# Attention value split moved to the Scalar and Pool engines, more tiles kept whole in later images, and a reordered per-image schedule with lagged probability copies

A Trainium2 kernel in raw Bass, reviewed for correctness before it was run.

## The reference

~~~python
import numpy as np
import jax
import jax.numpy as jnp
def _softmax(x, axis=-1):
    return jax.nn.softmax(x, axis=axis)
def _gelu(x):
    return jax.nn.gelu(x, approximate=True)
def _silu(x):
    return jax.nn.silu(x)
def _sigmoid(x):
    return jax.nn.sigmoid(x)
def _layernorm(x, axis=-1, eps=1e-05):
    m = jnp.mean(x, axis=axis, keepdims=True)
    v = jnp.var(x, axis=axis, keepdims=True)
    return (x - m) / jnp.sqrt(v + eps)
def _scatter_add(tgt, idx, src, axis=0):
    return tgt.at[idx].add(src)
def _segment_sum(src, seg, n):
    return jax.ops.segment_sum(src, seg, n)
kernel_name = 'mk_conv_seq_d2_conv_nchw256_r2_9fb0ec'
def setup_inputs(seed: int=0):
    np.random.seed(seed)
    _w = jnp.asarray
    def _rec_inputs():
        import jax
        import jax.numpy as jnp
        _gk = jax.random.key(seed)
        x = 7.22e-05 + 1 * jax.random.normal(jax.random.fold_in(_gk, 1), (8, 128, 32, 32), jnp.float32)
        return x
    x = _rec_inputs()
    def _L0_conv_setup():
        import jax, jax.numpy as jnp
        import numpy as np
        C = 128
        C_BAR = C // 8
        key = jax.random.key(seed)
        ks = jax.random.split(key, 8)
        B, H, W = (8, 32, 32)
        s = lambda fan_in: 1.0 / np.sqrt(fan_in)
        x = jax.random.normal(ks[0], (B, C, H, W), dtype=jnp.float32)
        Wf = jax.random.normal(ks[1], (C_BAR, C), dtype=jnp.float32) * s(C)
        bf = jax.random.normal(ks[2], (C_BAR,), dtype=jnp.float32) * 0.01
        Wg = jax.random.normal(ks[3], (C_BAR, C), dtype=jnp.float32) * s(C)
        bg = jax.random.normal(ks[4], (C_BAR,), dtype=jnp.float32) * 0.01
        Wh = jax.random.normal(ks[5], (C, C), dtype=jnp.float32) * s(C)
        bh = jax.random.normal(ks[6], (C,), dtype=jnp.float32) * 0.01
        gamma = jnp.full((1,), 0.5, dtype=jnp.float32)
        return {'x': x, 'Wf': Wf, 'bf': bf, 'Wg': Wg, 'bg': bg, 'Wh': Wh, 'bh': bh, 'gamma': gamma}
    _L0_conv_all = _L0_conv_setup()
    _L0_conv_in = {k: v for k, v in _L0_conv_all.items() if k in ('Wf', 'bf', 'Wg', 'bg', 'Wh', 'bh', 'gamma')}
    del _L0_conv_all
    def _L1_conv_setup():
        import jax, jax.numpy as jnp
        import numpy as np
        NUM_GROUPS = 32
        NUM_FEATURES = 128
        EPS = 1e-05
        key = jax.random.key(seed)
        x = jax.random.normal(key, (32, NUM_FEATURES, 32, 32), dtype=jnp.float32)
        gamma = jnp.ones((NUM_FEATURES,), jnp.float32)
        beta = jnp.zeros((NUM_FEATURES,), jnp.float32)
        return {'x': x, 'gamma': gamma, 'beta': beta}
    _L1_conv_all = _L1_conv_setup()
    _L1_conv_in = {k: v for k, v in _L1_conv_all.items() if k in ('gamma', 'beta')}
    del _L1_conv_all
    return {'x': x, 'L0_conv_Wf': _L0_conv_in['Wf'], 'L0_conv_bf': _L0_conv_in['bf'], 'L0_conv_Wg': _L0_conv_in['Wg'], 'L0_conv_bg': _L0_conv_in['bg'], 'L0_conv_Wh': _L0_conv_in['Wh'], 'L0_conv_bh': _L0_conv_in['bh'], 'L0_conv_gamma': _L0_conv_in['gamma'], 'L1_conv_gamma': _L1_conv_in['gamma'], 'L1_conv_beta': _L1_conv_in['beta']}
def reference(x, L0_conv_Wf, L0_conv_bf, L0_conv_Wg, L0_conv_bg, L0_conv_Wh, L0_conv_bh, L0_conv_gamma, L1_conv_gamma, L1_conv_beta):
    import jax
    import jax.numpy as jnp
    def _L0_conv_ref(x, Wf, bf, Wg, bg, Wh, bh, gamma):
        import jax, jax.numpy as jnp
        import numpy as np
        C = 128
        C_BAR = C // 8
        B, Cc, H, W = x.shape
        N = H * W
        xf = x.reshape(B, Cc, N)
        x_f = jnp.einsum('oc,bcn->bon', Wf, xf) + bf[None, :, None]
        x_g = jnp.einsum('oc,bcn->bon', Wg, xf) + bg[None, :, None]
        x_h = jnp.einsum('oc,bcn->bon', Wh, xf) + bh[None, :, None]
        s = jnp.einsum('bci,bcj->bij', x_f, x_g)
        beta = jax.nn.softmax(s, axis=-1)
        o = jnp.einsum('bci,bij->bcj', x_h, beta).reshape(B, Cc, H, W)
        return x + gamma[0] * o
    def _L1_conv_ref(x, gamma, beta):
        import jax, jax.numpy as jnp
        import numpy as np
        NUM_GROUPS = 32
        NUM_FEATURES = 128
        EPS = 1e-05
        B, C, H, W = x.shape
        k = NUM_FEATURES // NUM_GROUPS
        x_flat = x.reshape(B, C, H * W)
        nrm = jnp.linalg.norm(x_flat, axis=2, keepdims=True)
        x_n = x_flat / jnp.maximum(nrm, 1e-12)
        cos = jnp.einsum('bcn,bdn->cd', x_n, x_n) / B
        _, idx = jax.lax.top_k(-jnp.abs(cos).T, k)
        s = x.sum(axis=(2, 3))
        sq = (x * x).sum(axis=(2, 3))
        gs = s + s[:, idx[:, 1:]].sum(axis=-1)
        gsq = sq + sq[:, idx[:, 1:]].sum(axis=-1)
        N = k * H * W
        mean = gs / N
        var = gsq / N - mean * mean
        inv = jax.lax.rsqrt(var + EPS)
        x_hat = (x - mean[:, :, None, None]) * inv[:, :, None, None]
        return gamma[None, :, None, None] * x_hat + beta[None, :, None, None]
    def _gn(v, G=32, eps=1e-05):
        B_, C_, H_, W_ = v.shape
        g = v.reshape(B_, G, C_ // G, H_, W_)
        m = jnp.mean(g, axis=(2, 3, 4), keepdims=True)
        s = jnp.var(g, axis=(2, 3, 4), keepdims=True)
        return ((g - m) / jnp.sqrt(s + eps)).reshape(v.shape)
    def _ln_c(v, eps=1e-06):
        m = jnp.mean(v, axis=1, keepdims=True)
        s = jnp.var(v, axis=1, keepdims=True)
        return (v - m) / jnp.sqrt(s + eps)
    def _ln_t(v, eps=1e-05):
        m = jnp.mean(v, axis=-1, keepdims=True)
        s = jnp.var(v, axis=-1, keepdims=True)
        return (v - m) / jnp.sqrt(s + eps)
    def _to_tokens(v):
        B_, C_, H_, W_ = v.shape
        return v.reshape(B_, C_, H_ * W_).transpose(0, 2, 1)
    def _from_tokens(t, like):
        B_, C_, H_, W_ = like.shape
        return t.transpose(0, 2, 1).reshape(B_, C_, H_, W_)
    x = _L0_conv_ref(x, L0_conv_Wf, L0_conv_bf, L0_conv_Wg, L0_conv_bg, L0_conv_Wh, L0_conv_bh, L0_conv_gamma)
    x = _L1_conv_ref(x, L1_conv_gamma, L1_conv_beta)
    return x
_drawn_inputs = setup_inputs
def setup_inputs(seed=0):
    import zlib
    import numpy as np
    out = dict(_drawn_inputs(seed))
    spreads = {'L1_conv_gamma': (1.0, 0.2), 'L1_conv_beta': (0.0, 0.1)}
    factors = {'L0_conv_bf': 5.102, 'L0_conv_bg': 8.0, 'L0_conv_bh': 3.777}
    for name, (base, spread) in spreads.items():
        noise = np.random.default_rng([zlib.crc32(name.encode()), seed]).standard_normal(out[name].shape)
        drawn = base * np.exp(spread * noise) if base else spread * noise
        out[name] = jnp.asarray(drawn.astype(out[name].dtype))
    for name, factor in factors.items():
        out[name] = (out[name] * factor).astype(out[name].dtype)
    return out
~~~

## The kernel before

This version passed the check below.

~~~python
from contextlib import ExitStack
import numpy as np
import concourse.bass as bass
from concourse import mybir
F32 = mybir.dt.float32
F32R = mybir.dt.float32r
BF16 = mybir.dt.bfloat16
U32 = mybir.dt.uint32
ALU = mybir.AluOpType
ACT = mybir.ActivationFunctionType
AX_X = mybir.AxisListType.X
P = 128
BANK = 512
AHEAD = 4
SCALED = 2
PROBS = 6
PARTS = 5
PARTNERS = 3
NORM_FLOOR = 1e-12
GN_EPS = 1e-5
WARM_UPS = 8
WFG, BFG, NMASK, GAMMA, GNG, GNB, WHT = 0, 128, 129, 130, 131, 132, 133
BH, IDENT, IOTA, WIDE = WHT + 128, WHT + 256, WHT + 384, WHT + 512
WHOLE_FIRST = (0, 1, 2, 4)
WHOLE_LATER = ()
SCORED_FIRST = (3, 4, 6, 7, 9, 10, 11, 12)
def build(nc, x, wide, out):
    B, C, N = x.shape
    T = N // P
    H = N // BANK
    KP = 4 * 16
    TH = T // H
    L = B - 1
    TILES = T * B
    assert C == P and H == 2 and T == 8 and B >= 3
    def is_split(n):
        return n % T not in (WHOLE_FIRST if n < T else WHOLE_LATER)
    SPLIT_TILES = [n for n in range(TILES) if is_split(n)]
    WHOLE_TILES = [n for n in range(TILES) if not is_split(n)]
    split_at = {n: i for i, n in enumerate(SPLIT_TILES)}
    whole_at = {n: i for i, n in enumerate(WHOLE_TILES)}
    def scored_before(b, t):
        return min(SCORED_FIRST[t] if b == 0 else T * b + t + AHEAD + 1, TILES)
    def newly_scored(b, t):
        before = SCORED_FIRST[0] if b == 0 and t == 0 else scored_before(*divmod(T * b + t - 1, T))
        return range(before, scored_before(b, t))
    with ExitStack() as ctx:
        def sb(name, shape, dt=F32):
            return ctx.enter_context(nc.sbuf_tensor(name, shape, dt))
        def ps(name, shape):
            return ctx.enter_context(nc.psum_tensor(name, shape, F32))
        def sem(name):
            return ctx.enter_context(nc.semaphore(name))
        xy = sb("xy", [P, B, N])
        wd = sb("wd", [P, WIDE])
        warm = sb("warm", [P, BANK], BF16)
        low_bias = sb("low_bias", [P, 1])
        fg_neg = sb("fg_neg", [P, N], F32R)
        fg_parts = [sb(f"fg_parts{i}", [P, N], F32R) for i in range(2)]
        g_rows = [sb(f"g_rows{i}", [P, N], F32R) for i in range(2)]
        values = [sb(f"values{i}", [P, T, P]) for i in range(2)]
        probs = [sb(f"probs{i}", [P, N]) for i in range(PROBS)]
        vnorm = [sb(f"vnorm{i}", [P, P]) for i in range(T)]
        probs_high = [sb(f"probs_high{i}", [P, N], F32R) for i in range(PARTS)]
        probs_low = [sb(f"probs_low{i}", [P, N], F32R) for i in range(PARTS)]
        v_high = [sb(f"v_high{i}", [P, P], F32R) for i in range(T)]
        v_low = [sb(f"v_low{i}", [P, P], F32R) for i in range(T)]
        nmax = sb("nmax", [P, T])
        rsum = sb("rsum", [P, T])
        rinv = sb("rinv", [P, T])
        squares = sb("squares", [P, N])
        yT = sb("yT", [P, T, 2 * P], F32R)
        gram_high = sb("gram_high", [P, P])
        gram_rows = sb("gram_rows", [P, P])
        sums = sb("sums", [P, H, B])
        last_sq = sb("last_sq", [P, H])
        stats = sb("stats", [P, 2 * B])
        nsq = sb("nsq", [P, B])
        rnorm = sb("rnorm", [P, B])
        mhalf = sb("mhalf", [P, B])
        cos = sb("cos", [P, P])
        half_cos = sb("half_cos", [P, P])
        half_mean = sb("half_mean", [P, P])
        nabs = sb("nabs", [P, P])
        top = sb("top", [P, 8])
        top_at = sb("top_at", [P, 8], U32)
        partner = sb("partner", [P, PARTNERS, P], BF16)
        ident_b = sb("ident_b", [P, P], BF16)
        memberT = sb("memberT", [P, P])
        shares = sb("shares", [P, 2 * B])
        mean = sb("mean", [P, B])
        msq = sb("msq", [P, B])
        var = sb("var", [P, B])
        inv = sb("inv", [P, B])
        scl = sb("scl", [P, B])
        msc = sb("msc", [P, B])
        minv = sb("minv", [P, B])
        shf = sb("shf", [P, B])
        s_ps = [ps(f"s_ps{i}", [P, N]) for i in range(2)]
        o_ps = ps("o_ps", [P, N])
        w_ps = ps("w_ps", [P, N])
        head_in = [sem("head_in0"), sem("head_in1")]
        x_in = [None] + [sem(f"x_in{b}") for b in range(1, B)]
        table_in = sem("table_in")
        wfg_in = sem("wfg_in")
        const_in = sem("const_in")
        warm_set = sem("warm_set")
        halves_set = sem("halves_set")
        zeros_set = sem("zeros_set")
        bias_ready = sem("bias_ready")
        fg_proj = sem("fg_proj")
        neg_ready = sem("neg_ready")
        parts_ready = sem("parts_ready")
        g_head = sem("g_head")
        g_moved = [sem("g_moved0"), sem("g_moved1")]
        v_proj = sem("v_proj")
        v_ready = sem("v_ready")
        scores = sem("scores")
        max_ready = sem("max_ready")
        exp_done = sem("exp_done")
        rinv_ready = sem("rinv_ready")
        high_ready = sem("high_ready")
        low_ready = sem("low_ready")
        vh_ready = sem("vh_ready")
        vl_ready = sem("vl_ready")
        vn_ready = sem("vn_ready")
        first_half = sem("first_half")
        attended = sem("attended")
        y_ready = sem("y_ready")
        sq_ready = sem("sq_ready")
        sums_ready = sem("sums_ready")
        nsq_ready = sem("nsq_ready")
        rnorm_ready = sem("rnorm_ready")
        yT_made = sem("yT_made")
        yT_high = sem("yT_high")
        yT_ready = sem("yT_ready")
        gram_made = sem("gram_made")
        gram_half = sem("gram_half")
        gram_scaled = sem("gram_scaled")
        gram_turned = sem("gram_turned")
        gram_added = sem("gram_added")
        half_turned = sem("half_turned")
        tail = sem("tail")
        ident_ready = sem("ident_ready")
        partners_ready = sem("partners_ready")
        member_T = sem("member_T")
        memberT_ready = sem("memberT_ready")
        mom_made = sem("mom_made")
        var_ready = sem("var_ready")
        inv_ready = sem("inv_ready")
        scale_ready = sem("scale_ready")
        shift_ready = sem("shift_ready")
        v_out = sem("v_out")
        a_head = sem("a_head")
        a_out = sem("a_out")
        stored = sem("stored")
        ident = wd[:, IDENT:IDENT + P]
        halves = [slice(h * BANK, (h + 1) * BANK) for h in range(H)]
        f_rows, g_part_rows = slice(0, KP), slice(KP, P)
        ACT_IMAGES = [b for b in range(B) if b % 3 == 2]
        VEC_IMAGES = [b for b in range(1, B) if b % 3 != 2]
        GROUPS = [slice(0, 1), slice(1, 3), slice(3, B)]
        def shifts_for(b):
            return next(n for n, g in enumerate(GROUPS) if b < g.stop) + 1
        block = ctx.enter_context(nc.Block())
        @block.sync
        def _(sp):
            for h in range(H):
                sp.dma_start(xy[:, 0, halves[h]], x[0][:, halves[h]]).then_inc(head_in[h], 16)
            for b in range(1, B):
                if b == 2:
                    sp.wait_ge(const_in, 16)
                sp.dma_start(xy[:, b, :], x[b]).then_inc(x_in[b], 16)
            for b in range(1, B):
                for h in range(H):
                    sp.wait_ge(parts_ready, H * b + h + 1)
                    sp.dma_start(g_rows[b % 2][f_rows, halves[h]].bitcast(F32),
                                 fg_parts[b % 2][g_part_rows, halves[h]].bitcast(F32)).then_inc(g_moved[h], 16)
            sp.wait_ge(v_out, 1)
            sp.dma_start(out[0][:, halves[0]], xy[:, 0, halves[0]]).then_inc(stored, 16)
            sp.wait_ge(a_head, 1)
            sp.dma_start(out[0][:, halves[1]], xy[:, 0, halves[1]]).then_inc(stored, 16)
            for n, b in enumerate(VEC_IMAGES):
                sp.wait_ge(v_out, n + 2)
                sp.dma_start(out[b], xy[:, b, :]).then_inc(stored, 16)
            sp.wait_ge(stored, 16 * (B + 1))
        @block.gpsimd
        def _(pool):
            nc.gpsimd.memset(mhalf[:, :], -0.5).then_inc(halves_set, 1)
            pool.wait_ge(halves_set, 1)
            for i in range(2):
                nc.gpsimd.memset(g_rows[i][g_part_rows, :].bitcast(F32), 0.0).then_inc(zeros_set, 1)
            pool.wait_ge(zeros_set, 2)
            def low_part(n):
                i = split_at[n]
                pool.wait_ge(high_ready, i + 1)
                nc.gpsimd.tensor_tensor(probs_low[i % PARTS][:, :], probs[n % PROBS][:, :],
                                        probs_high[i % PARTS][:, :].bitcast(F32),
                                        ALU.subtract).then_inc(low_ready, 1)
            def invert_norm(b):
                if b < L:
                    pool.wait_ge(sq_ready, b + 1)
                    nc.gpsimd.tensor_scalar(nsq[:, b:b + 1], stats[:, b + B:b + B + 1], NORM_FLOOR ** 2, None,
                                            ALU.max).then_inc(nsq_ready, 1)
                else:
                    pool.wait_ge(sq_ready, L + 2)
                    nc.gpsimd.tensor_scalar(nsq[:, L:B], last_sq[:, 0:1], last_sq[:, 1:2], NORM_FLOOR ** 2,
                                            ALU.add, ALU.max).then_inc(nsq_ready, 1)
                pool.wait_ge(nsq_ready, b + 1)
                nc.gpsimd.tensor_tensor(rnorm[:, b:b + 1], nsq[:, b:b + 1], mhalf[:, 0:1],
                                        ALU.pow).then_inc(rnorm_ready, 1)
            for n in SPLIT_TILES:
                low_part(n)
                b, t = divmod(n, T)
                if b > 0 and t == 5:
                    invert_norm(b - 1)
            invert_norm(L)
            pool.wait_ge(table_in, 1)
            pool.wait_ge(var_ready, 1)
            for g in GROUPS:
                nc.gpsimd.tensor_tensor(inv[:, g], var[:, g], mhalf[:, g], ALU.pow).then_inc(inv_ready, 1)
        @block.scalar
        def _(act):
            act.dma_start(wd[:, 0:WHT], wide[:, 0:WHT]).then_inc(wfg_in, 16)
            act.dma_start(wd[:, WHT:WIDE], wide[:, WHT:WIDE]).then_inc(const_in, 16)
            act.wait_ge(halves_set, 1)
            nc.scalar.activation(inv[:, 0:1], mhalf[:, 0:1], ACT.Exp).then_inc(table_in, 1)
            def negate_high(b, h):
                act.wait_ge(fg_proj, H * b + h + 1)
                if b > 0:
                    act.wait_ge(parts_ready, H * (b - 1) + h + 1)
                nc.scalar.activation(fg_neg[:, halves[h]], w_ps[:, halves[h]], ACT.Identity,
                                     bias=low_bias[:, 0:1], scale=wd[:, NMASK:NMASK + 1]).then_inc(neg_ready, 1)
            def exp(n):
                act.wait_ge(max_ready, n + 1)
                if n >= PROBS:
                    act.wait_ge(attended, n - PROBS + 1)
                nc.scalar.activation(probs[n % PROBS][:, :], s_ps[n % 2][:, :], ACT.Exp,
                                     bias=nmax[:, n % T:n % T + 1],
                                     accum_out=rsum[:, n % T:n % T + 1]).then_inc(exp_done, 1)
            def high_part(n):
                i = split_at[n]
                act.wait_ge(exp_done, n + 1)
                if i >= PARTS:
                    act.wait_ge(attended, SPLIT_TILES[i - PARTS] + 1)
                nc.scalar.activation(probs_high[i % PARTS][:, :], probs[n % PROBS][:, :],
                                     ACT.Copy).then_inc(high_ready, 1)
            def scale_values(n):
                b, t = divmod(n, T)
                act.wait_ge(rinv_ready, n + 1)
                act.wait_ge(v_ready, H * b + t // TH + 1)
                if b > 0:
                    act.wait_ge(attended, n - T + 1)
                nc.scalar.activation(vnorm[t][:, :], values[b % 2][:, t, :], ACT.Copy,
                                     scale=rinv[:, t:t + 1]).then_inc(vn_ready, 1)
            act.wait_ge(wfg_in, 16)
            act.wait_ge(bias_ready, 1)
            for h in range(H):
                negate_high(0, h)
            exp(0)
            exp(1)
            scale_values(0)
            exp(2)
            scale_values(1)
            for b in range(B):
                for t in range(T):
                    if t < 2 and b < L:
                        negate_high(b + 1, t)
                    for n in newly_scored(b, t):
                        exp(n)
                        if is_split(n):
                            high_part(n)
                    n = T * b + t + SCALED
                    if n < TILES and not is_split(n):
                        scale_values(n)
                    if t == 0 and b > 0:
                        act.wait_ge(y_ready, H * b)
                        nc.scalar.activation(squares[:, :], xy[:, b - 1, :], ACT.Square,
                                             accum_out=stats[:, b - 1 + B:b + B]).then_inc(sq_ready, 1)
                    if t == 2 and b > 0:
                        act.wait_ge(yT_made, b)
                        nc.scalar.activation(yT[:, :, 0:P], w_ps[:, :].rearrange("p (t c) -> p t c", c=P),
                                             ACT.Copy).then_inc(yT_high, 1)
            def square(h):
                act.wait_ge(y_ready, H * L + 1 + h)
                nc.scalar.activation(squares[:, halves[h]], xy[:, L, halves[h]], ACT.Square,
                                     accum_out=last_sq[:, h:h + 1]).then_inc(sq_ready, 1)
            square(0)
            act.wait_ge(gram_made, L)
            for h in range(H):
                act.wait_ge(yT_made, L + 1 + h)
                nc.scalar.activation(yT[:, h * TH:(h + 1) * TH, 0:P],
                                     s_ps[h][:, halves[0]].rearrange("p (t c) -> p t c", c=P),
                                     ACT.Copy).then_inc(yT_high, 1)
            square(1)
            act.wait_ge(shift_ready, 1)
            nc.scalar.activation(xy[:, 0, halves[1]], xy[:, 0, halves[1]], ACT.Identity, bias=shf[:, 0:1],
                                 scale=scl[:, 0:1]).then_inc(a_head, 1)
            for n, b in enumerate(ACT_IMAGES):
                act.wait_ge(shift_ready, shifts_for(b))
                nc.scalar.activation(xy[:, b, :], xy[:, b, :], ACT.Identity, bias=shf[:, b:b + 1],
                                     scale=scl[:, b:b + 1]).then_inc(a_out, 1)
                act.wait_ge(a_out, n + 1)
                act.dma_start(out[b], xy[:, b, :]).then_inc(stored, 16)
        @block.vector
        def _(dve):
            def row_max(n):
                dve.wait_ge(scores, n + 1)
                nc.vector.reduce_max(nmax[:, n % T:n % T + 1], s_ps[n % 2][:, :], AX_X,
                                     negate=True).then_inc(max_ready, 1)
            def invert_sum(n):
                dve.wait_ge(exp_done, n + 1)
                nc.vector.reciprocal(rinv[:, n % T:n % T + 1], rsum[:, n % T:n % T + 1]).then_inc(rinv_ready, 1)
            def split_values(n):
                b, t = divmod(n, T)
                dve.wait_ge(rinv_ready, n + 1)
                dve.wait_ge(v_ready, H * b + t // TH + 1)
                nc.vector.tensor_scalar(v_high[t][:, :], values[b % 2][:, t, :], rinv[:, t:t + 1], None,
                                        ALU.mult).then_inc(vh_ready, 1)
                dve.wait_ge(vh_ready, split_at[n] + 1)
                nc.vector.scalar_tensor_tensor(v_low[t][:, :], values[b % 2][:, t, :], rinv[:, t:t + 1],
                                               v_high[t][:, :].bitcast(F32), ALU.mult,
                                               ALU.subtract).then_inc(vl_ready, 1)
            def parts(to, rows, h, done):
                nc.vector.scalar_tensor_tensor(to, w_ps[rows, halves[h]], wd[rows, BFG:BFG + 1],
                                               fg_neg[rows, halves[h]].bitcast(F32), ALU.add,
                                               ALU.add).then_inc(done, 1)
            def make_parts(b, h):
                dve.wait_ge(neg_ready, H * b + h + 1)
                parts(fg_parts[b % 2][:, halves[h]], slice(0, P), h, parts_ready)
            def add_value_bias(b, h, source):
                dve.wait_ge(v_proj, H * b + h + 1)
                bias = wd[:, BH:BH + P].rearrange("p (a c) -> p a c", a=1).to_broadcast([P, TH, P])
                nc.vector.tensor_tensor(values[b % 2][:, h * TH:(h + 1) * TH, :],
                                        source[:, halves[h]].rearrange("p (t c) -> p t c", c=P),
                                        bias, ALU.add).then_inc(v_ready, 1)
            def residual(b, h):
                nc.vector.scalar_tensor_tensor(xy[:, b, halves[h]], o_ps[:, halves[h]], wd[:, GAMMA:GAMMA + 1],
                                               xy[:, b, halves[h]], ALU.mult, ALU.add,
                                               accum_out=sums[:, h, b:b + 1]).then_inc(y_ready, 1)
            def low_part(tiles, source):
                nc.vector.tensor_tensor(yT[:, tiles, P:2 * P], source.rearrange("p (t c) -> p t c", c=P),
                                        yT[:, tiles, 0:P].bitcast(F32), ALU.subtract).then_inc(yT_ready, 1)
            def scale_gram(b, product):
                dve.wait_ge(gram_made, b + 1)
                dve.wait_ge(rnorm_ready, b + 1)
                nc.vector.tensor_scalar(gram_high[:, :], product[:, 0:P], rnorm[:, b:b + 1], 0.5,
                                        ALU.mult, ALU.mult).then_inc(gram_half, 1)
                dve.wait_ge(gram_half, b + 1)
                nc.vector.scalar_tensor_tensor(gram_rows[:, :], product[:, P:2 * P], rnorm[:, b:b + 1],
                                               gram_high[:, :], ALU.mult, ALU.add).then_inc(gram_scaled, 1)
            def add_gram(b, turned):
                dve.wait_ge(gram_turned, b + 1)
                dve.wait_ge(gram_added, b + 1)
                nc.vector.scalar_tensor_tensor(half_cos[:, :], turned, rnorm[:, b:b + 1], half_cos[:, :],
                                               ALU.mult, ALU.add).then_inc(gram_added, 1)
            nc.vector.memset(warm[:, :], 0.0).then_inc(warm_set, 1)
            nc.vector.memset(half_cos[:, :], 0.0).then_inc(gram_added, 1)
            dve.wait_ge(wfg_in, 16)
            nc.vector.tensor_tensor(low_bias[:, :], wd[:, BFG:BFG + 1], wd[:, NMASK:NMASK + 1],
                                    ALU.mult).then_inc(bias_ready, 1)
            for h in range(H):
                dve.wait_ge(neg_ready, h + 1)
                parts(g_rows[0][f_rows, halves[h]], g_part_rows, h, g_head)
                if h == 0:
                    make_parts(0, 0)
            dve.wait_ge(const_in, 16)
            add_value_bias(0, 0, o_ps)
            row_max(0)
            add_value_bias(0, 1, o_ps)
            row_max(1)
            invert_sum(0)
            make_parts(0, 1)
            row_max(2)
            invert_sum(1)
            nc.vector.tensor_copy(ident_b[:, :], ident).then_inc(ident_ready, 1)
            for b in range(B):
                for t in range(T):
                    if t == 0 and b > 0:
                        dve.wait_ge(attended, T * b)
                        for h in range(H):
                            residual(b - 1, h)
                    if t in (1, 2) and b < L:
                        make_parts(b + 1, t - 1)
                    if t in (5, 6) and b < L:
                        add_value_bias(b + 1, t - 5, w_ps)
                    for n in newly_scored(b, t):
                        row_max(n)
                    n = T * b + t + SCALED
                    if n < TILES:
                        invert_sum(n)
                        if is_split(n):
                            split_values(n)
                    if t == 0 and b > 1:
                        add_gram(b - 2, w_ps[:, BANK:BANK + P])
                    if t == 3 and b > 0:
                        dve.wait_ge(yT_high, b)
                        for h in range(H):
                            low_part(slice(h * TH, (h + 1) * TH), w_ps[:, halves[h]])
                    if t == 7 and b > 0:
                        scale_gram(b - 1, w_ps)
            for h in range(H):
                if h == 0:
                    dve.wait_ge(first_half, 1)
                else:
                    dve.wait_ge(attended, TILES)
                residual(L, h)
            add_gram(L - 1, w_ps[:, BANK:BANK + P])
            for h in range(H):
                dve.wait_ge(yT_high, L + 1 + h)
                low_part(slice(h * TH, (h + 1) * TH), s_ps[h][:, halves[0]])
            scale_gram(L, o_ps)
            dve.wait_ge(sq_ready, L + 2)
            nc.vector.tensor_tensor(stats[:, 2 * B - 1:2 * B], last_sq[:, 0:1], last_sq[:, 1:2],
                                    ALU.add).then_inc(sums_ready, 1)
            dve.wait_ge(y_ready, H * B)
            nc.vector.tensor_tensor(stats[:, 0:B], sums[:, 0, :], sums[:, 1, :], ALU.add).then_inc(sums_ready, 1)
            add_gram(L, o_ps[:, BANK:BANK + P])
            steps = [0]
            def step(instruction):
                steps[0] += 1
                instruction.then_inc(tail, 1)
                dve.wait_ge(tail, steps[0])
            dve.wait_ge(gram_added, B + 1)
            step(nc.vector.tensor_scalar(half_mean[:, :], half_cos[:, :], 1.0 / B, None, ALU.mult))
            dve.wait_ge(half_turned, 1)
            step(nc.vector.scalar_tensor_tensor(cos[:, :], s_ps[0][:, BANK:BANK + P], 1.0 / B, half_mean[:, :],
                                                ALU.mult, ALU.add))
            step(nc.vector.scalar_tensor_tensor(nabs[:, :], cos[:, :], -1.0, cos[:, :], ALU.mult, ALU.min))
            step(nc.vector.max(top[:, :], nabs[:, :]))
            step(nc.vector.max_index(top_at[:, :], top[:, :], nabs[:, :]))
            iota = wd[:, IOTA:IOTA + P].rearrange("p (a c) -> p a c", a=1).to_broadcast([P, PARTNERS, P])
            at = top_at[:, 1:PARTNERS + 1].rearrange("p (k a) -> p k a", a=1).to_broadcast([P, PARTNERS, P])
            nc.vector.tensor_tensor(partner[:, :, :], iota, at, ALU.is_equal).then_inc(partners_ready, 1)
            dve.wait_ge(sums_ready, 2)
            nc.vector.tensor_scalar(shares[:, :], stats[:, :], 1.0 / ((PARTNERS + 1) * N), None,
                                    ALU.mult).then_inc(sums_ready, 1)
            dve.wait_ge(member_T, 1)
            nc.vector.tensor_copy(memberT[:, :], w_ps[:, 0:P]).then_inc(memberT_ready, 1)
            dve.wait_ge(mom_made, 1)
            step(nc.vector.tensor_copy(mean[:, :], o_ps[:, 0:B]))
            step(nc.vector.tensor_tensor(msq[:, :], mean[:, :], mean[:, :], ALU.mult))
            nc.vector.scalar_tensor_tensor(var[:, :], o_ps[:, B:2 * B], GN_EPS, msq[:, :], ALU.add,
                                           ALU.subtract).then_inc(var_ready, 1)
            step(nc.vector.tensor_scalar(msc[:, :], mean[:, :], wd[:, GNG:GNG + 1], -1.0, ALU.mult, ALU.mult))
            for n, g in enumerate(GROUPS):
                dve.wait_ge(inv_ready, n + 1)
                nc.vector.tensor_scalar(scl[:, g], inv[:, g], wd[:, GNG:GNG + 1], None,
                                        ALU.mult).then_inc(scale_ready, 1)
                if n == 0:
                    nc.vector.tensor_scalar(shf[:, g], msc[:, g], inv[:, g], wd[:, GNB:GNB + 1], ALU.mult,
                                            ALU.add).then_inc(shift_ready, 1)
                else:
                    step(nc.vector.tensor_tensor(minv[:, g], inv[:, g], msc[:, g], ALU.mult))
                    nc.vector.tensor_scalar(shf[:, g], minv[:, g], wd[:, GNB:GNB + 1], None,
                                            ALU.add).then_inc(shift_ready, 1)
                dve.wait_ge(scale_ready, n + 1)
                dve.wait_ge(shift_ready, n + 1)
                if n == 0:
                    nc.vector.tensor_scalar(xy[:, 0, halves[0]], xy[:, 0, halves[0]], scl[:, 0:1], shf[:, 0:1],
                                            ALU.mult, ALU.add).then_inc(v_out, 1)
                for b in VEC_IMAGES:
                    if shifts_for(b) == n + 1:
                        nc.vector.tensor_scalar(xy[:, b, :], xy[:, b, :], scl[:, b:b + 1], shf[:, b:b + 1],
                                                ALU.mult, ALU.add).then_inc(v_out, 1)
        @block.tensor
        def _(pe):
            def keep_warm(to):
                for _ in range(WARM_UPS):
                    nc.tensor.matmul(to[:, halves[0]], warm[:, 0:P], warm[:, :], start=True, stop=True)
            def project_fg(b, h):
                nc.tensor.matmul(w_ps[:, halves[h]], wd[:, WFG:WFG + P], xy[:, b, halves[h]],
                                 start=True, stop=True).then_inc(fg_proj, 1)
            def project_values(b, to, h):
                for t in range(h * TH, (h + 1) * TH):
                    last = nc.tensor.matmul(to[:, t * P:(t + 1) * P], xy[:, b, t * P:(t + 1) * P],
                                            wd[:, WHT:WHT + P], start=True, stop=True)
                last.then_inc(v_proj, 1)
            def score(n):
                b, t = divmod(n, T)
                if n >= 2:
                    pe.wait_ge(exp_done, n - 1)
                if t == 0 and b > 0:
                    pe.wait_ge(g_moved[0], 16 * b)
                    pe.wait_ge(g_moved[1], 16 * b)
                if t % TH == 0:
                    pe.wait_ge(parts_ready, H * b + t // TH + 1)
                for h in halves:
                    last = nc.tensor.matmul(s_ps[n % 2][:, h], fg_parts[b % 2][:, t * P:(t + 1) * P],
                                            g_rows[b % 2][:, h], start=True, stop=True)
                last.then_inc(scores, 1)
            def attend(n):
                b, t = divmod(n, T)
                if is_split(n):
                    i = split_at[n]
                    pe.wait_ge(vl_ready, i + 1)
                    pe.wait_ge(low_ready, i + 1)
                    high, low = probs_high[i % PARTS], probs_low[i % PARTS]
                    products = [(v_high[t], high), (v_low[t], high), (v_high[t], low)]
                else:
                    pe.wait_ge(vn_ready, whole_at[n] + 1)
                    products = [(vnorm[t], probs[n % PROBS])]
                for h in range(H):
                    if t == 0 and b > 0:
                        pe.wait_ge(y_ready, H * (b - 1) + h + 1)
                    for k, (weights, rows) in enumerate(products):
                        last = nc.tensor.matmul(o_ps[:, halves[h]], weights[:, :], rows[:, halves[h]],
                                                start=(t == 0 and k == 0),
                                                stop=(t == T - 1 and k == len(products) - 1))
                    if h == 0 and n == TILES - 1:
                        last.then_inc(first_half, 1)
                last.then_inc(attended, 1)
            def transposes(source, to, tiles, first=0):
                for t in tiles:
                    last = nc.tensor.transpose(to[:, (t - first) * P:(t - first + 1) * P],
                                               source[:, t * P:(t + 1) * P], ident)
                return last
            def gram(to, tiles):
                for t in tiles:
                    last = nc.tensor.matmul(to[:, 0:2 * P], yT[:, t, 0:P], yT[:, t, :], start=(t == 0),
                                            stop=(t == T - 1))
                return last
            def turn_gram(b, to):
                pe.wait_ge(gram_scaled, b + 1)
                nc.tensor.transpose(to, gram_rows[:, :], ident).then_inc(gram_turned, 1)
            def next_fg(b, h):
                pe.wait_ge(x_in[b + 1], 16)
                if b == 0:
                    pe.wait_ge(parts_ready, h + 1)
                    pe.wait_ge(g_head, h + 1)
                elif b == 1:
                    pe.wait_ge(v_ready, H * b + h + 1)
                elif h == 0:
                    pe.wait_ge(gram_scaled, b - 1)
                else:
                    pe.wait_ge(gram_added, b)
                project_fg(b + 1, h)
            def turn_y(b):
                if b < L:
                    pe.wait_ge(parts_ready, H * (b + 2))
                else:
                    pe.wait_ge(gram_added, b)
                transposes(xy[:, b - 1, :], w_ps, range(T)).then_inc(yT_made, 1)
            def next_values(b, h):
                if b == 0:
                    pe.wait_ge(parts_ready, H + h + 1)
                else:
                    pe.wait_ge(yT_ready, H * (b - 1) + h + 1)
                project_values(b + 1, w_ps, h)
            pe.wait_ge(warm_set, 1)
            keep_warm(o_ps)
            pe.wait_ge(wfg_in, 16)
            for h in range(H):
                pe.wait_ge(head_in[h], 16)
                project_fg(0, h)
            pe.wait_ge(const_in, 16)
            for h in range(H):
                project_values(0, o_ps, h)
            pe.wait_ge(zeros_set, 2)
            pe.wait_ge(g_head, H)
            for n in range(SCORED_FIRST[0]):
                score(n)
            pe.wait_ge(v_ready, H)
            for b in range(B):
                for t in range(T):
                    for n in newly_scored(b, t):
                        score(n)
                    if t < 2 and b < L:
                        next_fg(b, t)
                    attend(T * b + t)
                    if t == 2 and b > 0:
                        turn_y(b)
                    if t in (4, 5) and b < L:
                        next_values(b, t - 4)
                    if t == 6 and b > 0:
                        if b < L:
                            pe.wait_ge(v_ready, H * (b + 1) + 1)
                        pe.wait_ge(yT_ready, H * b)
                        gram(w_ps, range(T)).then_inc(gram_made, 1)
                    if t == 7 and b > 0:
                        if b < L:
                            pe.wait_ge(v_ready, H * (b + 2))
                        turn_gram(b - 1, w_ps[:, BANK:BANK + P])
            for h in range(H):
                pe.wait_ge(y_ready, H * L + 1 + h)
                transposes(xy[:, L, :], s_ps[h], range(h * TH, (h + 1) * TH), first=h * TH).then_inc(yT_made, 1)
            for h in range(H):
                pe.wait_ge(yT_ready, H * L + 1 + h)
                last = gram(o_ps, range(h * TH, (h + 1) * TH))
            last.then_inc(gram_made, 1)
            turn_gram(L, o_ps[:, BANK:BANK + P])
            pe.wait_ge(gram_added, B + 1)
            nc.tensor.transpose(s_ps[0][:, BANK:BANK + P], half_cos[:, :], ident).then_inc(half_turned, 1)
            pe.wait_ge(ident_ready, 1)
            nc.tensor.matmul(w_ps[:, 0:P], ident_b[:, :], ident_b[:, :], start=True, stop=False)
            pe.wait_ge(partners_ready, 1)
            for k in range(PARTNERS):
                last = nc.tensor.matmul(w_ps[:, 0:P], partner[:, k, :], ident_b[:, :], start=False,
                                        stop=(k == PARTNERS - 1))
            last.then_inc(member_T, 1)
            pe.wait_ge(memberT_ready, 1)
            pe.wait_ge(sums_ready, 3)
            nc.tensor.matmul(o_ps[:, 0:2 * B], memberT[:, :], shares[:, :], start=True, stop=True).then_inc(mom_made, 1)
def kernel(x, L0_conv_Wf, L0_conv_bf, L0_conv_Wg, L0_conv_bg, L0_conv_Wh, L0_conv_bh, L0_conv_gamma,
           L1_conv_gamma, L1_conv_beta):
    import concourse.bacc as bacc
    from concourse.bass_utils import run_bass_kernel_spmd
    f32 = np.float32
    a = {k: np.asarray(v) for k, v in locals().items() if k.startswith(("x", "L"))}
    B, C, Hh, Ww = a["x"].shape
    CB = a["L0_conv_Wf"].shape[0]
    wide = np.zeros((P, WIDE), f32)
    wide[:, WFG:WFG + P] = np.concatenate([a["L0_conv_Wf"].T] * 4 + [a["L0_conv_Wg"].T] * 4, axis=1)
    wide[:, WHT:WHT + P] = a["L0_conv_Wh"].T
    wide[:, BH:BH + P] = a["L0_conv_bh"][None, :]
    wide[:, IDENT:IDENT + P] = np.eye(P, dtype=f32)
    wide[:, IOTA:IOTA + P] = np.arange(P, dtype=f32)[None, :]
    wide[:, BFG] = np.concatenate([a["L0_conv_bf"]] * 4 + [a["L0_conv_bg"]] * 4)
    low = np.repeat(np.array([0, 1, 0, 1, 0, 0, 1, 1], f32), CB)
    wide[:, NMASK] = np.where(low > 0, f32(-1), f32(0))
    wide[:, GAMMA] = a["L0_conv_gamma"][0]
    wide[:, GNG] = a["L1_conv_gamma"]
    wide[:, GNB] = a["L1_conv_beta"]
    arrays = {"x_dram": np.ascontiguousarray(a["x"].reshape(B, C, Hh * Ww)), "wide_dram": wide}
    nc = bacc.Bacc("TRN2", target_bir_lowering=False, num_devices=1)
    args = [nc.dram_tensor(k, v.shape, F32, kind="ExternalInput").ap() for k, v in arrays.items()]
    args.append(nc.dram_tensor("out_dram", (B, C, Hh * Ww), F32, kind="ExternalOutput").ap())
    build(nc, *args)
    r = run_bass_kernel_spmd(nc, [arrays], core_ids=[0])
    return r.results[0]["out_dram"].reshape(B, C, Hh, Ww)
~~~

## The change

The change takes load off the Vector engine in steady state. Vector makes only the normalised values `vnorm`, Scalar writes the rounded `v_high`, and Pool subtracts the two to get `v_low`. Two tiles of every later image now go through the plain fp32 product. In later images the high and low probability copies run one tile behind the exponentials, driven by a shared helper `newly_copied`, and the gram transpose moves to the start of a later image so that PE does not wait for it.

~~~diff
--- before.py
+++ after.py
@@ -21,9 +21,9 @@
 WARM_UPS = 8
 WFG, BFG, NMASK, GAMMA, GNG, GNB, WHT = 0, 128, 129, 130, 131, 132, 133
 BH, IDENT, IOTA, WIDE = WHT + 128, WHT + 256, WHT + 384, WHT + 512
 WHOLE_FIRST = (0, 1, 2, 4)
-WHOLE_LATER = ()
+WHOLE_LATER = (1, 4)
 SCORED_FIRST = (3, 4, 6, 7, 9, 10, 11, 12)
 def build(nc, x, wide, out):
     B, C, N = x.shape
     T = N // P
@@ -35,16 +35,20 @@
     assert C == P and H == 2 and T == 8 and B >= 3
     def is_split(n):
         return n % T not in (WHOLE_FIRST if n < T else WHOLE_LATER)
     SPLIT_TILES = [n for n in range(TILES) if is_split(n)]
-    WHOLE_TILES = [n for n in range(TILES) if not is_split(n)]
     split_at = {n: i for i, n in enumerate(SPLIT_TILES)}
-    whole_at = {n: i for i, n in enumerate(WHOLE_TILES)}
     def scored_before(b, t):
         return min(SCORED_FIRST[t] if b == 0 else T * b + t + AHEAD + 1, TILES)
     def newly_scored(b, t):
         before = SCORED_FIRST[0] if b == 0 and t == 0 else scored_before(*divmod(T * b + t - 1, T))
         return range(before, scored_before(b, t))
+    def newly_copied(b, t):
+        n = newly_scored(b, t)
+        lag = 0 if b == 0 else 1
+        start = n.start if b == 0 or (b == 1 and t == 0) else n.start - lag
+        stop = TILES if b == L and n.start == TILES else n.stop - lag
+        return range(start, max(start, stop))
     with ExitStack() as ctx:
         def sb(name, shape, dt=F32):
             return ctx.enter_context(nc.sbuf_tensor(name, shape, dt))
         def ps(name, shape):
@@ -67,8 +71,9 @@
         v_low = [sb(f"v_low{i}", [P, P], F32R) for i in range(T)]
         nmax = sb("nmax", [P, T])
         rsum = sb("rsum", [P, T])
         rinv = sb("rinv", [P, T])
+        v_sums = sb("v_sums", [P, T])
         squares = sb("squares", [P, N])
         yT = sb("yT", [P, T, 2 * P], F32R)
         gram_high = sb("gram_high", [P, P])
         gram_rows = sb("gram_rows", [P, P])
@@ -208,13 +213,24 @@
                                             ALU.add, ALU.max).then_inc(nsq_ready, 1)
                 pool.wait_ge(nsq_ready, b + 1)
                 nc.gpsimd.tensor_tensor(rnorm[:, b:b + 1], nsq[:, b:b + 1], mhalf[:, 0:1],
                                         ALU.pow).then_inc(rnorm_ready, 1)
-            for n in SPLIT_TILES:
-                low_part(n)
-                b, t = divmod(n, T)
-                if b > 0 and t == 5:
-                    invert_norm(b - 1)
+            def low_values(n):
+                t = n % T
+                pool.wait_ge(vn_ready, n + 1)
+                pool.wait_ge(vh_ready, split_at[n] + 1)
+                nc.gpsimd.tensor_tensor(v_low[t][:, :], vnorm[t][:, :], v_high[t][:, :].bitcast(F32),
+                                        ALU.subtract).then_inc(vl_ready, 1)
+            for b in range(B):
+                for t in range(T):
+                    for n in newly_copied(b, t):
+                        if is_split(n):
+                            low_part(n)
+                    n = T * b + t + SCALED
+                    if n < TILES and is_split(n):
+                        low_values(n)
+                    if b > 0 and t == 6:
+                        invert_norm(b - 1)
             invert_norm(L)
             pool.wait_ge(table_in, 1)
             pool.wait_ge(var_ready, 1)
             for g in GROUPS:
@@ -244,44 +260,45 @@
                 if i >= PARTS:
                     act.wait_ge(attended, SPLIT_TILES[i - PARTS] + 1)
                 nc.scalar.activation(probs_high[i % PARTS][:, :], probs[n % PROBS][:, :],
                                      ACT.Copy).then_inc(high_ready, 1)
-            def scale_values(n):
+            def high_values(n):
                 b, t = divmod(n, T)
                 act.wait_ge(rinv_ready, n + 1)
                 act.wait_ge(v_ready, H * b + t // TH + 1)
                 if b > 0:
                     act.wait_ge(attended, n - T + 1)
-                nc.scalar.activation(vnorm[t][:, :], values[b % 2][:, t, :], ACT.Copy,
-                                     scale=rinv[:, t:t + 1]).then_inc(vn_ready, 1)
+                nc.scalar.activation(v_high[t][:, :], values[b % 2][:, t, :], ACT.Copy,
+                                     scale=rinv[:, t:t + 1]).then_inc(vh_ready, 1)
             act.wait_ge(wfg_in, 16)
             act.wait_ge(bias_ready, 1)
             for h in range(H):
                 negate_high(0, h)
-            exp(0)
-            exp(1)
-            scale_values(0)
-            exp(2)
-            scale_values(1)
+            for n in range(SCORED_FIRST[0]):
+                exp(n)
             for b in range(B):
                 for t in range(T):
+                    for n in newly_scored(b, t):
+                        exp(n)
+                        if b == 0 and is_split(n):
+                            high_part(n)
+                    if b > 0:
+                        for n in newly_copied(b, t):
+                            if is_split(n):
+                                high_part(n)
+                    n = T * b + t + SCALED
+                    if n < TILES and is_split(n):
+                        high_values(n)
                     if t < 2 and b < L:
                         negate_high(b + 1, t)
-                    for n in newly_scored(b, t):
-                        exp(n)
-                        if is_split(n):
-                            high_part(n)
-                    n = T * b + t + SCALED
-                    if n < TILES and not is_split(n):
-                        scale_values(n)
-                    if t == 0 and b > 0:
+                    if t == 3 and b > 0:
+                        act.wait_ge(yT_made, b)
+                        nc.scalar.activation(yT[:, :, 0:P], w_ps[:, :].rearrange("p (t c) -> p t c", c=P),
+                                             ACT.Copy).then_inc(yT_high, 1)
+                    if t == 5 and b > 0:
                         act.wait_ge(y_ready, H * b)
                         nc.scalar.activation(squares[:, :], xy[:, b - 1, :], ACT.Square,
                                              accum_out=stats[:, b - 1 + B:b + B]).then_inc(sq_ready, 1)
-                    if t == 2 and b > 0:
-                        act.wait_ge(yT_made, b)
-                        nc.scalar.activation(yT[:, :, 0:P], w_ps[:, :].rearrange("p (t c) -> p t c", c=P),
-                                             ACT.Copy).then_inc(yT_high, 1)
             def square(h):
                 act.wait_ge(y_ready, H * L + 1 + h)
                 nc.scalar.activation(squares[:, halves[h]], xy[:, L, halves[h]], ACT.Square,
                                      accum_out=last_sq[:, h:h + 1]).then_inc(sq_ready, 1)
@@ -310,18 +327,16 @@
                                      negate=True).then_inc(max_ready, 1)
             def invert_sum(n):
                 dve.wait_ge(exp_done, n + 1)
                 nc.vector.reciprocal(rinv[:, n % T:n % T + 1], rsum[:, n % T:n % T + 1]).then_inc(rinv_ready, 1)
-            def split_values(n):
+            def scale_values(n):
                 b, t = divmod(n, T)
                 dve.wait_ge(rinv_ready, n + 1)
                 dve.wait_ge(v_ready, H * b + t // TH + 1)
-                nc.vector.tensor_scalar(v_high[t][:, :], values[b % 2][:, t, :], rinv[:, t:t + 1], None,
-                                        ALU.mult).then_inc(vh_ready, 1)
-                dve.wait_ge(vh_ready, split_at[n] + 1)
-                nc.vector.scalar_tensor_tensor(v_low[t][:, :], values[b % 2][:, t, :], rinv[:, t:t + 1],
-                                               v_high[t][:, :].bitcast(F32), ALU.mult,
-                                               ALU.subtract).then_inc(vl_ready, 1)
+                if b > 0:
+                    dve.wait_ge(attended, n - T + 1)
+                nc.vector.tensor_scalar(vnorm[t][:, :], values[b % 2][:, t, :], rinv[:, t:t + 1], 0.0,
+                                        ALU.mult, ALU.add, accum_out=v_sums[:, t:t + 1]).then_inc(vn_ready, 1)
             def parts(to, rows, h, done):
                 nc.vector.scalar_tensor_tensor(to, w_ps[rows, halves[h]], wd[rows, BFG:BFG + 1],
                                                fg_neg[rows, halves[h]].bitcast(F32), ALU.add,
                                                ALU.add).then_inc(done, 1)
@@ -371,33 +386,34 @@
             row_max(1)
             invert_sum(0)
             make_parts(0, 1)
             row_max(2)
+            scale_values(0)
             invert_sum(1)
+            scale_values(1)
             nc.vector.tensor_copy(ident_b[:, :], ident).then_inc(ident_ready, 1)
             for b in range(B):
                 for t in range(T):
                     if t == 0 and b > 0:
                         dve.wait_ge(attended, T * b)
                         for h in range(H):
                             residual(b - 1, h)
-                    if t in (1, 2) and b < L:
-                        make_parts(b + 1, t - 1)
-                    if t in (5, 6) and b < L:
-                        add_value_bias(b + 1, t - 5, w_ps)
                     for n in newly_scored(b, t):
                         row_max(n)
                     n = T * b + t + SCALED
                     if n < TILES:
                         invert_sum(n)
-                        if is_split(n):
-                            split_values(n)
+                        scale_values(n)
                     if t == 0 and b > 1:
                         add_gram(b - 2, w_ps[:, BANK:BANK + P])
+                    if t < 2 and b < L:
+                        make_parts(b + 1, t)
                     if t == 3 and b > 0:
                         dve.wait_ge(yT_high, b)
                         for h in range(H):
                             low_part(slice(h * TH, (h + 1) * TH), w_ps[:, halves[h]])
+                    if t in (4, 5) and b < L:
+                        add_value_bias(b + 1, t - 4, w_ps)
                     if t == 7 and b > 0:
                         scale_gram(b - 1, w_ps)
             for h in range(H):
                 if h == 0:
@@ -497,9 +513,9 @@
                     pe.wait_ge(low_ready, i + 1)
                     high, low = probs_high[i % PARTS], probs_low[i % PARTS]
                     products = [(v_high[t], high), (v_low[t], high), (v_high[t], low)]
                 else:
-                    pe.wait_ge(vn_ready, whole_at[n] + 1)
+                    pe.wait_ge(vn_ready, n + 1)
                     products = [(vnorm[t], probs[n % PROBS])]
                 for h in range(H):
                     if t == 0 and b > 0:
                         pe.wait_ge(y_ready, H * (b - 1) + h + 1)
@@ -520,8 +536,10 @@
                     last = nc.tensor.matmul(to[:, 0:2 * P], yT[:, t, 0:P], yT[:, t, :], start=(t == 0),
                                             stop=(t == T - 1))
                 return last
             def turn_gram(b, to):
+                if b < L - 1:
+                    pe.wait_ge(v_ready, H * (b + 3))
                 pe.wait_ge(gram_scaled, b + 1)
                 nc.tensor.transpose(to, gram_rows[:, :], ident).then_inc(gram_turned, 1)
             def next_fg(b, h):
                 pe.wait_ge(x_in[b + 1], 16)
@@ -564,8 +582,10 @@
             for b in range(B):
                 for t in range(T):
                     for n in newly_scored(b, t):
                         score(n)
+                    if t == 0 and b > 1:
+                        turn_gram(b - 2, w_ps[:, BANK:BANK + P])
                     if t < 2 and b < L:
                         next_fg(b, t)
                     attend(T * b + t)
                     if t == 2 and b > 0:
@@ -576,12 +596,9 @@
                         if b < L:
                             pe.wait_ge(v_ready, H * (b + 1) + 1)
                         pe.wait_ge(yT_ready, H * b)
                         gram(w_ps, range(T)).then_inc(gram_made, 1)
-                    if t == 7 and b > 0:
-                        if b < L:
-                            pe.wait_ge(v_ready, H * (b + 2))
-                        turn_gram(b - 1, w_ps[:, BANK:BANK + P])
+            turn_gram(L - 1, w_ps[:, BANK:BANK + P])
             for h in range(H):
                 pe.wait_ge(y_ready, H * L + 1 + h)
                 transposes(xy[:, L, :], s_ps[h], range(h * TH, (h + 1) * TH), first=h * TH).then_inc(yT_made, 1)
             for h in range(H):
~~~

## The check

The check is the build for the chip, then a run in the instruction-level simulator with its race detector on. The run must end, and the outputs must be finite and agree with the reference within bounds. The ways it can end:

A. it passes
B. a data race: two accesses to the same memory (SBUF, PSUM or DRAM) that nothing orders, a PSUM bank conflict among them
C. a semaphore race: a wait that different increments can meet, or an increment or clear that is not ordered with a wait and can change what the wait sees
D. deadlock or hang: instructions wait on each other for ever, whether the build finds the cycle, the simulator stops, or the run times out
E. NaN or inf turns up in an output or on the way
F. wrong values: finite, but they differ from the reference by more than the check allows
G. a read of memory that was never written or still holds another tile's data, or an access out of bounds
H. the build refuses the kernel: no space, an operand or instruction that the hardware rules do not allow, or a check of the builder such as low-precision accumulation
I. the chip stops the program with an error

## The review, before the run

Constants: B=8, T=8, L=7, TILES=64, PROBS=6, PARTS=5. Split tiles are 3, 5, 6, 7 in image 0 and t in {0,2,3,5,6,7} afterwards, so 4 + 7·6 = 46.

**Value buffers.** Vector writes `vnorm[t]` after `dve.wait_ge(attended, n - T + 1)`. Scalar writes `v_high[t]` behind the same bound. Pool writes `v_low[t]` after `vn_ready` and `vh_ready`. PE waits on `vl_ready` or on `vn_ready, n + 1`, so a finished attend covers every reader of the old tile. `scale_values` runs once for each n from 0 to 63, so `vn_ready` counts correctly. `vh_ready` and `vl_ready` follow `split_at`. Safe.

**`rinv`, `rsum`, `nmax`, `values`.** Scalar now reads `rinv` and `values`. Reuse of `rinv`, `rsum` and `nmax` eight tiles later, and of `values` two images later, is ordered through `exp_done` and `attended`. Safe.

**`w_ps`.**
- `turn_gram(b-2)` at t=0 waits for `v_ready` ≥ 2(b+1), which frees bank 1, and for `gram_scaled` ≥ b-1.
- `next_fg(b,1)` waits for `gram_added` ≥ b, which `add_gram(b-2)` supplies at Vector (b,0).
- `turn_y` waits for both halves of `make_parts`, or for `gram_added` ≥ 7 in the last image.
- The trailing `turn_gram(L - 1, ...)` finds bank 1 free through `yT_ready` ≥ 14.

Safe.

**Deadlock.** At step m, PE needs `low_part(m)` and `low_values(m)`, which Pool issues about three and two steps earlier. Scalar's `exp(m+4)` needs `attended` ≥ m-1. `high_part(m+3)` needs at most tile m-3. `scale_gram(b-1)` at (b,7) needs `rnorm` from Pool (b,6), which needs the square at Scalar (b,5). Image 0 and the tail also close without a cycle.

**Builder rules and numerics.** `tensor_scalar` with `accum_out` writes `v_sums`, which nothing reads. The SBUF page of the Trainium skill excludes that form from the two-port modes, which explains its use beside Pool. The 0.0 leaves the product unchanged. Fp32 whole tiles already share an accumulation group with split ones in image 0.

**Probability copies: the least trusted place.** In image b ≥ 1, `newly_scored(b,t)` is {8b+t+4} and `newly_copied` gives {8b+t+3}. At (7,3) scoring is range(63,64) and copying is {62}.

At (7,4) scoring is range(64,64). There `start = n.start - lag` = 63, and `stop = TILES if b == L and n.start == TILES` = 64, so tile 63 is copied. At (7,5), (7,6) and (7,7) `newly_scored` is again range(64,64), so `newly_copied` again returns range(63,64). `max(start, stop)` removes nothing.

Tile 63 is split (63 % 8 = 7). Scalar therefore issues `high_part(63)` four times, and Pool issues `low_part(63)` four times. Here i = 45, so each Scalar call rewrites `probs_high[0]` and each Pool call rewrites `probs_low[0]`.

The first `high_part(63)` raises `high_ready` to 46, which releases Pool's `low_part(63)` to read `probs_high[0]`. Scalar then runs `high_values(62)` and writes `probs_high[0]` again. Its waits are `exp_done` ≥ 64, `attended` ≥ `SPLIT_TILES[40]` + 1, and the `rinv_ready`, `v_ready` and older `attended` bounds of `high_values(62)`. None of them follows Pool's read of tile 63.

The later repeats are no better. PE starts `attend(63)` on `low_ready` ≥ 46, which the first Pool subtraction already gives. It reads `probs_high[0]` and `probs_low[0]` with the remaining rewrites unordered against it.

The rewrites carry the same bytes, so the output may be right. The accesses are still an unordered write against a read on different engines. Pool's two-input subtraction over 1024 columns is slow enough for real overlap. The additional increments (three on each of `high_ready` and `low_ready`, which end at 49) each come from one engine in order and satisfy no wait wrongly, so this is a memory race and not a semaphore race.

Chances: A 4%, B 89%, C 1%, D 2%, E 0.5%, F 1%, G 0.5%, H 2%, I 0%.
Forecast: B

## The result

The version failed with a data race.

~~~text
RaceCondition: Single-core race (core 0)
WRITE(probs_high0) without proper synchronization with prior op READ(probs_high0) which is Pool instruction #110, but this WRITE is only synchronized with Pool instructions through #105.
Prior Instruction I-359 :  PL TensorTensor wait:S[high_ready]>=46 out=[dt.float32r@probs_low0_set:[[1024, 128], [1, 1024]]] in=[dt.float32@probs3_set:[[1024, 128], [1, 1024]], dt.float32@probs_high0_set:[[1024, 128], [1, 1024]]] op=AluOpType.subtract  update:S[low_ready]++1
Current Instruction I-962 : ACT Activation wait:S[attended]>=57 out=[dt.float32r@probs_high0_set:[[1024, 128], [1, 1024]]] in=[dt.float32@probs3_set:[[1024, 128], [1, 1024]], 0, 1, 0] func=ActivationFunctionType.Copy  update:S[high_ready]++1
~~~

## The repair

A later version passed the same check. Against the failing version:

~~~diff
--- before.py
+++ after.py
@@ -42,12 +42,13 @@
     def newly_scored(b, t):
         before = SCORED_FIRST[0] if b == 0 and t == 0 else scored_before(*divmod(T * b + t - 1, T))
         return range(before, scored_before(b, t))
+    def copied_before(b, t):
+        if b == 0:
+            return scored_before(b, t)
+        return min(scored_before(b, t) - 1, TILES) + (T * b + t > TILES - AHEAD - 1)
     def newly_copied(b, t):
-        n = newly_scored(b, t)
-        lag = 0 if b == 0 else 1
-        start = n.start if b == 0 or (b == 1 and t == 0) else n.start - lag
-        stop = TILES if b == L and n.start == TILES else n.stop - lag
-        return range(start, max(start, stop))
+        before = SCORED_FIRST[0] if b == 0 and t == 0 else copied_before(*divmod(T * b + t - 1, T))
+        return range(before, copied_before(b, t))
     with ExitStack() as ctx:
         def sb(name, shape, dt=F32):
             return ctx.enter_context(nc.sbuf_tensor(name, shape, dt))
~~~

## Why

**The fault.** The lines are in `newly_copied`. In the last image, newly_scored(7,3) is range(63,64). From (7,4) on, `scored_before` is capped at 64, so newly_scored is range(64,64) on each of the trips (7,4), (7,5), (7,6) and (7,7).

On all four trips `start` is `n.start - lag` = 63. The line `stop = TILES if b == L and n.start == TILES else n.stop - lag` gives 64, because its condition describes a state that lasts four trips. The helper keeps no record of what it has already returned, so range(63,64) comes back four times. `max(start, stop)` only stops a negative range.

Tile 63 is split, since 63 % 8 = 7, and `split_at[63]` is 45. Scalar and Pool both drive their copies from this helper, so each issues its tile-63 copy four times. The slot is 45 % 5 = 0, and the probabilities are in `probs[63 % 6]`, which is `probs3`.

**How the message comes about.**
1. At Scalar (7,4), `high_part(63)` writes `probs_high0` and raises `high_ready` to 46.
2. Pool's `low_part(63)` waits for `high_ready` ≥ 46 and reads `probs_high0` and `probs3`. This is the printed prior instruction.
3. Scalar runs `high_values(62)` and at (7,5) writes `probs_high0` again. Its slot wait is `SPLIT_TILES[40] + 1` = 56 + 1 = 57, the printed `wait:S[attended]>=57`. That bound belongs to the slot's older tenant, tile 56.

Scalar's latest knowledge of Pool comes through PE. `exp(63)` needs score(63), and the yT copy at (7,3) needs turn_y(7). PE issues both after attend(58), which waited for `low_values(58)`. From there Pool's next operations are low_values(59), low_part(61), low_part(62), low_values(61) and low_part(63). That is five, the distance from #105 to #110. This fits the first Pool read against the (7,5) rewrite. The message prints no trip, so the match is by count.

**The repair.** `copied_before` is a running bound. For b ≥ 1 it is scored_before − 1, plus 1 once `T * b + t > TILES - AHEAD - 1`, that is from step 60, (7,4). Its values at steps 59, 60 and 61 are 63, 64 and 64. `newly_copied` now returns the interval between the previous trip's bound and this one. Tile 63 is returned once, at (7,4), and later trips get range(64,64).

This is a cure: the repeated instructions no longer exist. No wait was added or loosened.

The `b == 0` branch and the `SCORED_FIRST[0]` start reproduce the old ranges for image 0. At (1,0) both versions are empty, and from (1,1) to (7,4) they agree. `min(..., TILES)` does nothing, since `scored_before` is already capped. The passing run also shows that the rest of the change, which the repair left alone, meets the check.

**What is not settled.** The failing run stopped at this pair. The third and fourth rewrites are unordered against PE's reads of `probs_high0` and `probs_low0` in attend(63); this follows from the code but was not reported. The output values of the failing version were not shown.

## On a chip

Wrong values are unlikely: each repeat copies the same unchanged `probs3` into `probs_high0`, so the bytes are the same, and the surer cost is three wasted Scalar copies and three wasted Pool subtractions in the tail. The overview page of the Trainium skill does call unsynchronised access to one memory by two engines a real hazard, and nothing shown says what a read during a rewrite of identical bytes returns. This rests on the code and is not run on a chip.

## The review in hindsight

The review was right, in cause and in letter. The deciding step was to evaluate the helper on the trips after its special case first applies: "At (7,5), (7,6) and (7,7) `newly_scored` is again range(64,64), so `newly_copied` again returns range(63,64)." It then worked out the slot, 45 % 5 = 0, and saw that the wait on `SPLIT_TILES[40]` + 1 concerns the older tile. The tool named the same buffer, the same pair of engines and the same wait value.

Two small statements are inexact. "PE starts `attend(63)` on `low_ready` ≥ 46, which the first Pool subtraction already gives" leaves out that attend(63) also waits for `vl_ready` ≥ 46. Pool raises that in low_values(63), after its second low_part(63) and after Scalar's second high_part(63), so only the third and fourth rewrites are unordered against PE.

"`newly_copied` gives {8b+t+3}" for image b ≥ 1 does not hold at (1,0), where the result is range(12,12), because image 0 had already copied tile 11. Nothing in the forecast depends on either.

The review listed the right waits, those Scalar passes between its first and second writes of tile 63, but did not trace each to its source. The `rinv_ready` ≥ 63 wait leads to Vector's invert_sum(62), and nothing Vector has waited for by then follows Pool's first low_part(63).

## What to carry to other kernels

When a schedule helper returns "what is new on this trip", evaluate it on every trip after its input saturates, and check that its ranges cover each index exactly once. Intervals between consecutive values of one monotone bound repeat nothing, and they miss nothing if the bound starts and ends at the right indices, while a special case tested on a lasting state can repeat. A reuse wait computed from a tile index protects the slot's previous tenant, so a second issue of the same tile passes it at once and, unless another wait orders it, races with the tile's own readers. Rewriting identical bytes is still a race to the detector.
